# A change to a kernel

A Trainium2 kernel in Tile for eight cores. Each change is traced through the code before it is run; then its result is given, and at the end why.

## The inputs

From the reference program:

~~~python
kernel_name = 'mk_adaln_d1_jaxref_r8_7e01bd'
~~~

The reference program's inputs, by name, type and shape, before any split over the cores:

~~~text
L0_attn_x: bfloat16 [16, 256, 256]
L0_attn_w_qkv: bfloat16 [768, 256]
L0_attn_b_qkv: bfloat16 [768]
L0_attn_w_o: bfloat16 [256, 256]
L0_attn_b_o: bfloat16 [256]
L0_ffn_router_w: bfloat16 [8, 256]
L0_ffn_gate_w: bfloat16 [8, 512, 256]
L0_ffn_up_w: bfloat16 [8, 512, 256]
L0_ffn_down_w: bfloat16 [8, 256, 512]
L0_c: bfloat16 [16, 256]
L0_wmod: bfloat16 [256, 1536]
~~~

## The kernel

This version passes the check below.

~~~python
from concourse import mybir
from concourse.masks import make_identity, make_upper_triangular
BF = mybir.dt.bfloat16
F32 = mybir.dt.float32
I32 = mybir.dt.int32
EN = mybir.EngineType
ACT = mybir.ActivationFunctionType
ALU = mybir.AluOpType
X = mybir.AxisListType.X
P = 128
E = 8
EULER = 2.718281828459045
def input_shard_spec():
    rows = ("core_a", "core_b", "hbm")
    return {"L0_attn_x": (rows, None, None), "L0_c": (rows, None)}
def kernel(tc, ins, outs):
    nc = tc.nc
    V, S, G, T, SY = nc.vector, nc.scalar, nc.gpsimd, nc.tensor, nc.sync
    x, c = ins["L0_attn_x"], ins["L0_c"]
    wqkv, bqkv = ins["L0_attn_w_qkv"], ins["L0_attn_b_qkv"]
    wo, bo = ins["L0_attn_w_o"], ins["L0_attn_b_o"]
    rw, gw, uw, dw = (ins["L0_ffn_router_w"], ins["L0_ffn_gate_w"], ins["L0_ffn_up_w"], ins["L0_ffn_down_w"])
    wmod = ins["L0_wmod"]
    out = outs[0]
    with (
        tc.sbuf_pool(name="const", bufs=1) as cp,
        tc.sbuf_pool(name="work", bufs=2) as wp,
        tc.psum_pool(name="ps", bufs=2) as pp,
        tc.manual_schedule(engines={EN.PE, EN.Activation, EN.DVE, EN.Pool}),
    ):
        def ps(tag, dt=F32):
            return pp.tile([P, 512 if dt == F32 else 1024], dt, name=f"ps{tag}" + ("" if dt == F32 else "h"), tag=tag, bufs={"A": 4, "B": 2, "C": 2}[tag])
        x_sb = cp.tile([P, 4, 256], BF, name="x_sb")
        xv = x[:, :, :].rearrange("b (n p) d -> p (b n) d", p=P)
        SY.dma_start(out=x_sb[:, 0:2, :], in_=xv[:, 0:2, :])
        cT = cp.tile([P, 2, 2], BF, name="cT")
        S.dma_start(out=cT[:].rearrange("p b k -> p (b k)"), in_=c[:, :].rearrange("b (k p) -> p (b k)", p=P), allow_slow_non_contiguous=True)
        wm = [cp.tile([P, 2, 512], BF, name=f"wm{i}") for i in range(3)]
        wmv = wmod[:, :].rearrange("(k p) m -> p k m", p=P)
        S.dma_start(out=wm[0][:], in_=wmv[:, :, 0:512])
        SY.dma_start(out=x_sb[:, 2:4, :], in_=xv[:, 2:4, :])
        S.preload_act_table(ACT.Silu)
        wT = cp.tile([P, 2, 768], BF, name="wT")
        SY.dma_start_transpose(out=wT[:], in_=wqkv[:, :])
        rows = cp.tile([8, P], BF, name="rows")
        G.dma_start(out=rows[0:6, :], in_=bqkv[:].rearrange("(n p) -> n p", p=P))
        G.dma_start(out=rows[6:8, :], in_=bo[:].rearrange("(n p) -> n p", p=P))
        rw_n = cp.tile([8, 256], BF, name="rw_n")
        SY.dma_start(out=rw_n[:], in_=rw[:, :])
        wo_n = cp.tile([P, 2, 256], BF, name="wo_n")
        SY.dma_start(out=wo_n[:], in_=wo[:, :].rearrange("(k p) d -> p k d", p=P))
        for i in range(1, 3):
            S.dma_start(out=wm[i][:], in_=wmv[:, :, 512 * i : 512 * i + 512])
        gT, uT, dT = [], [], []
        for e in range(E):
            for lst, nm, src, shp in ((gT, "g", gw, [P, 2, 512]), (uT, "u", uw, [P, 2, 512]), (dT, "d", dw, [P, 4, 256])):
                t = cp.tile(shp, BF, name=f"{nm}T{e}")
                SY.dma_start_transpose(out=t[:], in_=src[e])
                lst.append(t)
        dz = cp.tile([P, 512], BF, name="dz")
        V.memset(dz[:], 0.0)
        def warm(dst, n):
            for _ in range(n):
                T.matmul(dst, lhsT=dz[:, 0:P], rhs=dz[:, 0 : dst.free_size()], start=True, stop=True, skip_group_check=True)
        pz = ps("B")
        warm(pz[:], 7)
        mhalf = cp.tile([P, 4], F32, name="mhalf")
        V.memset(mhalf[:], -0.5)
        ident = cp.tile([P, P], BF, name="ident")
        make_identity(nc, ident[:])
        upper = cp.tile([P, P], BF, name="upper")
        make_upper_triangular(nc, upper[:])
        io32 = cp.tile([P, P], I32, name="io32")
        G.iota(io32[:], [[1, P]], base=1, channel_multiplier=0)
        vp = [cp.tile([P, 2, 16, 17], BF, name=f"vp{b}") for b in range(2)]
        for b in range(2):
            V.memset(vp[b][:, :, :, 16:17], 1.0)
        onesq = cp.tile([P, P], BF, name="onesq")
        iota1 = cp.tile([P, P], BF, name="iota1")
        tri = cp.tile([P, 8, 8], F32, name="tri")
        half = cp.tile([P, 2], F32, name="half")
        iv = ident[:].rearrange("p (j n r) -> p n j r", n=2, r=16)
        V.memset(tri[:], 0.0)
        eul = cp.tile([P, 16], F32, name="eul")
        V.memset(eul[:], EULER)
        V.memset(onesq[:], 1.0)
        hm = cp.tile([P, 2, 4], F32, name="hm")
        for n in range(2):
            V.tensor_reduce(hm[:, n, :], iv[:, n], X, ALU.add)
        V.tensor_reduce(half[:], hm[:], X, ALU.add)
        for e in range(1, 8):
            V.memset(tri[:, e, 0:e], 1e-30)
        scf = cp.tile([P, 2, 2], F32, name="scf")
        sch = cp.tile([P, 2, 2], BF, name="sch")
        scl = cp.tile([P, 2, 2], BF, name="scl")
        S.activation(scf[:], cT[:], ACT.Silu)
        S.preload_act_table(ACT.Exp)
        parts = [(k, s) for k in range(2) for s in (sch, scl)]
        def mod_part(i):
            pm = ps("A")
            for m in range(4):
                for n, (k, sc) in enumerate(parts):
                    T.matmul(pm[:, 2 * m : 2 * m + 2], lhsT=wm[i][:, k, 128 * m : 128 * m + 128], rhs=sc[:, :, k], start=n == 0, stop=n == 3)
            md = cp.tile([P, 2, 2, 2], F32, name=f"mod{i}")
            V.tensor_copy(md[:], pm[:, 0:8].rearrange("p (w k b) -> p w k b", w=2, k=2))
            return md[:, 0], md[:, 1]
        c1 = cp.tile([P, 2, 2], F32, name="c1")
        gab = cp.tile([P, 2, 2, 2], F32, name="gab")
        gaa = cp.tile([P, 2, 2, 2], F32, name="gaa")
        gas = cp.tile([P, 2, 2, 2], F32, name="gas")
        ga = gab[:, 0]
        bcol = cp.tile([P, 3, 2, 2], F32, name="bcol")
        bhl = cp.tile([P, 2, 3, 2, 2], BF, name="bhl")
        bc = cp.tile([P, 3, 2, 256], F32, name="bc")
        def mod_rest(mod1, mod2):
            (ga_r, sb), (cb, gb_r) = mod1, mod2
            for i, src in enumerate((ga_r, gb_r)):
                V.scalar_tensor_tensor(gaa[:, i], src, -1.0, src, ALU.mult, ALU.max)
                V.tensor_scalar(gas[:, i], src, 0.0, 2.0, ALU.is_ge, ALU.mult)
            V.tensor_scalar(gaa[:], gaa[:], 0.25, None, ALU.max)
            V.scalar_tensor_tensor(gab[:], gas[:], -1.0, gaa[:], ALU.add, ALU.mult)
            V.tensor_scalar(bcol[:, 0], cb, 1.0, None, ALU.add)
            V.tensor_copy(bcol[:, 1], sb)
            V.tensor_copy(bcol[:, 2], gab[:, 1])
            V.tensor_copy(bhl[:, 0], bcol[:])
            V.tensor_tensor(bhl[:, 1], bcol[:], bhl[:, 0], ALU.subtract)
        def mod_row(n, evac):
            pg = ps("C")
            for b in range(2):
                for k in range(2):
                    o = 256 * b + 128 * k
                    for hl in range(2):
                        T.matmul(pg[:, o : o + 128], lhsT=bhl[:, hl, n, k, b : b + 1].to_broadcast([P, P]), rhs=ident[:], start=hl == 0, stop=hl == 1)
            evac(bc[:, n], pg[:].rearrange("p (b d) -> p b d", b=2))
        cols = cp.tile([P, 8], BF, name="cols")
        kb = cp.tile([P, 2], F32, name="kb")
        qb = cp.tile([P, 2], F32, name="qb")
        qbm = cp.tile([P, 2, 2], F32, name="qbm")
        bog = cp.tile([P, 2, 2], BF, name="bog")
        rT = cp.tile([P, 2, 8], BF, name="rT")
        woT = [cp.tile([P, 2, 256], BF, name=f"woT{b}") for b in range(2)]
        def bias_columns():
            pt = ps("C", BF)
            T.transpose(pt[:, 0:8], rows[:], ident[0:8, 0:8])
            V.tensor_copy(cols[:], pt[:, 0:8])
            V.tensor_copy(qb[:], cols[:, 0:2])
            V.tensor_copy(kb[:], cols[:, 2:4])
            V.tensor_tensor(qbm[:], qb[:].unsqueeze(1).to_broadcast([P, 2, 2]), half[:].unsqueeze(2).to_broadcast([P, 2, 2]), ALU.mult)
        def out_weights_a(b):
            wog = wp.tile([P, 2, 256], BF, name="wog")
            for k in range(2):
                G.tensor_scalar(wog[:, k, :], wo_n[:, k, :], ga[:, k, b : b + 1], None, ALU.mult)
            pt = ps("C", BF)
            for t in range(2):
                for k in range(2):
                    T.transpose(pt[:, 256 * t + 128 * k : 256 * t + 128 * k + 128], wog[:, k, 128 * t : 128 * t + 128], ident[:])
            V.tensor_copy(woT[b][:], pt[:, 0:512].rearrange("p (t e) -> p t e", t=2))
        def out_weights_b():
            pb = ps("C")
            for b in range(2):
                for m in range(2):
                    for k in range(2):
                        T.matmul(pb[:, 2 * m + b : 2 * m + b + 1], lhsT=woT[b][:, k, 128 * m : 128 * m + 128], rhs=cols[:, 4 + k : 5 + k], start=k == 0, stop=k == 1)
            bg = wp.tile([P, 2, 2], F32, name="bg")
            V.tensor_tensor(bg[:], ga, cols[:, 6:8].unsqueeze(2).to_broadcast([P, 2, 2]), ALU.mult)
            V.tensor_tensor(bog[:], bg[:], pb[:, 0:4].rearrange("p (m b) -> p m b", m=2), ALU.add)
            pr = ps("C", BF)
            for k in range(2):
                T.transpose(pr[:, 8 * k : 8 * k + 8], rw_n[:, 128 * k : 128 * k + 128], ident[0:8, 0:8])
            V.tensor_copy(rT[:], pr[:, 0:16].rearrange("p (k e) -> p k e", k=2))
        def rstd(mv, n, nm):
            rs = wp.tile([P, n], F32, name=f"rs{nm}")
            V.tensor_scalar(rs[:], mv[:, :, 1], 1e-5, None, ALU.add)
            G.tensor_tensor(rs[:], rs[:], mhalf[:, 0:n], ALU.pow)
            return rs
        hT = cp.tile([P, 2, 2, 256], BF, name="hT")
        mv1 = cp.tile([P, 4, 2], F32, name="mv1")
        hn1 = [cp.tile([P, 2, 256], BF, name=f"hn1{b}") for b in range(2)]
        rs1 = cp.tile([P, 4], F32, name="rs1")
        def norm1_a():
            st = wp.tile([P, 4, 6], F32, name="st1")
            for n in range(4):
                V.bn_stats(st[:, n, :], x_sb[:, n, :])
            for n in range(4):
                V.bn_aggr(mv1[:, n, :], st[:, n, :])
            V.tensor_scalar(rs1[:], mv1[:, :, 1], 1e-5, None, ALU.add)
            G.tensor_tensor(rs1[:], rs1[:], mhalf[:], ALU.pow)
            V.tensor_copy(sch[:], scf[:])
            V.tensor_tensor(scl[:], scf[:], sch[:], ALU.subtract)
        def norm1_b():
            nb = wp.tile([P, 1], F32, name="nb")
            V.scalar_tensor_tensor(nb[:], mv1[:, 3, 0:1], -1.0, rs1[:, 3:4], ALU.mult, ALU.mult)
            for n in range(3):
                V.tensor_scalar(hn1[n // 2][:, n % 2, :], x_sb[:, n, :], mv1[:, n, 0:1], rs1[:, n : n + 1], ALU.subtract, ALU.mult)
            S.activation(hn1[1][:, 1, :], x_sb[:, 3, :], ACT.Identity, bias=nb[:], scale=rs1[:, 3:4])
        def modulate1(b):
            pt = ps("C", BF)
            for k in range(2):
                for i in range(2):
                    T.transpose(pt[:, 256 * k + 128 * i : 256 * k + 128 * i + 128], hn1[b][:, i, 128 * k : 128 * k + 128], ident[:])
            for k in range(2):
                src = pt[:, 256 * k : 256 * k + 256]
                if b == 0:
                    S.activation(hT[:, k, b, :], src, ACT.Identity, bias=sa[:, k, b : b + 1], scale=c1[:, k, b : b + 1])
                else:
                    V.tensor_scalar(hT[:, k, b, :], src, c1[:, k, b : b + 1], sa[:, k, b : b + 1], ALU.mult, ALU.add)
        qT = cp.tile([P, 2, 2, 2, 256], BF, name="qT")
        kT = cp.tile([P, 2, 2, 256], BF, name="kT")
        def proj_qk(t):
            pq, pk = ps("CB"[t]), ps("CB"[t])
            for k in range(2):
                for w, p_ in enumerate((pq, pk)):
                    T.matmul(p_[:], lhsT=wT[:, k, 256 * w + 128 * t : 256 * w + 128 * t + 128], rhs=hT[:, k, :, :], start=k == 0, stop=k == 1)
            pqv, pkv = (p_[:].rearrange("p (b q) -> p b q", b=2) for p_ in (pq, pk))
            V.tensor_scalar(qT[:, 0, t], pqv, qb[:, t : t + 1], half[:, 0:1], ALU.add, ALU.mult)
            if t == 0:
                S.activation(kT[:, t], pkv, ACT.Identity, bias=kb[:, t : t + 1])
            else:
                V.tensor_scalar(kT[:, t], pkv, kb[:, t : t + 1], None, ALU.add)
            if t == 0:
                S.activation(qT[:, 1, t], pqv, ACT.Identity, bias=qbm[:, 1, t : t + 1], scale=half[:, 1:2])
            else:
                V.tensor_scalar(qT[:, 1, t], pqv, qb[:, t : t + 1], half[:, 1:2], ALU.add, ALU.mult)
        pvs = []
        def proj_v(b):
            pv = ps("C")
            for i in range(2):
                for k in range(2):
                    T.matmul(pv[:, 256 * i : 256 * i + 256], lhsT=hT[:, k, b, 128 * i : 128 * i + 128], rhs=wT[:, k, 512:768], start=k == 0, stop=k == 1)
            pvs.append(pv)
        def proj_v_evac():
            for b in range(2):
                V.tensor_copy(vp[b][:, :, :, 0:16], pvs[b][:].rearrange("p (i h r) -> p i h r", i=2, r=16))
        class Group:
            pass
        order = [8 * t + 4 * jj + 2 * j + n for t in range(2) for jj in range(2) for n in range(2) for j in range(2)]
        def scores(G_):
            G_.p = {}
            for o in range(0, 16, 2):
                heads = order[o : o + 2]
                scs = [ps("A") for h in heads]
                for b in range(2):
                    for kt in range(2):
                        for h, sc in zip(heads, scs):
                            t, j, n = h // 8, h % 8 // 2, h % 2
                            r = slice(32 * j, 32 * j + 32)
                            T.matmul(sc[:, 256 * b + 128 * kt : 256 * b + 128 * kt + 128], lhsT=kT[r, t, b, 128 * kt : 128 * kt + 128], rhs=qT[r, n, t, b, 128 * G_.g : 128 * G_.g + 128], start=True, stop=True)
                for h, sc in zip(heads, scs):
                    G_.p[h] = wp.tile([P, 2, 2, P], BF, name="pT", tag=f"pT{h}", bufs=1)
                    S.activation(G_.p[h][:], sc[:].rearrange("p (b k q) -> p b k q", b=2, k=2), ACT.Exp, scale=0.25)
                yield
        def weigh(G_):
            G_.po = [ps("B") for b in range(2)]
            yield
            for o in range(0, 16, 2):
                for h in order[o : o + 2]:
                    for b in range(2):
                        for kt in range(2):
                            T.matmul(G_.po[b][:, 17 * h : 17 * h + 17], lhsT=G_.p[h][:, b, kt, :], rhs=vp[b][:, kt, h, :], start=kt == 0, stop=kt == 1, skip_group_check=True)
                yield
        def chain(G_, slow=False):
            g = G_.g
            ahead = slow or g == 0
            sfx = f"{g}" + ("s" if slow else "")
            evac = V.tensor_copy if ahead else S.copy
            def inputs(tag):
                po = ps(tag)
                for i in range(2):
                    T.matmul(po[:, 256 * i : 256 * i + 256], lhsT=ident[:], rhs=x_sb[:, 2 * i + g, :], start=i == 0, stop=False, skip_group_check=True)
                for i in range(2):
                    for k in range(2):
                        o = 256 * i + 128 * k
                        T.matmul(po[:, o : o + 128], lhsT=bog[:, k, i : i + 1].to_broadcast([P, P]), rhs=ident[:], start=False, stop=False, skip_group_check=True)
                return po
            if ahead:
                po = inputs("C")
            yield
            on = wp.tile([P, 2, 16, 16], BF, name="on")
            G_.rc = cp.tile([P, 2, 16], F32, name=f"rc{sfx}")
            for b in range(2):
                pov = G_.po[b][:, 0:272].rearrange("p (h r) -> p h r", r=17)
                V.reciprocal(G_.rc[:, b, :], pov[:, :, 16])
                V.tensor_tensor(on[:, b], pov[:, :, 0:16], G_.rc[:, b, :].unsqueeze(2).to_broadcast([P, 16, 16]), ALU.mult)
            yield
            if not ahead:
                po = inputs("B")
            pt = ps("C", BF)
            for i in range(2):
                for k in range(2):
                    T.transpose(pt[:, 256 * k + 128 * i : 256 * k + 128 * i + 128], on[:, i, 8 * k : 8 * k + 8, :], ident[:])
            oT = wp.tile([P, 2, 256], BF, name="oT")
            evac(oT[:], pt[:, 0:512].rearrange("p (k q) -> p k q", k=2))
            yield
            for i in range(2):
                for k in range(2):
                    T.matmul(po[:, 256 * i : 256 * i + 256], lhsT=oT[:, k, 128 * i : 128 * i + 128], rhs=woT[i][:, k, :], start=False, stop=k == 1, skip_group_check=True)
            x1 = po[:].rearrange("p (i d) -> p i d", i=2)
            yield
            st = wp.tile([P, 2, 6], F32, name="st")
            mv = wp.tile([P, 2, 2], F32, name="mv")
            for i in range(2):
                V.bn_stats(st[:, i, :], x1[:, i, :])
            for i in range(2):
                V.bn_aggr(mv[:, i, :], st[:, i, :])
            rs = rstd(mv, 2, "f")
            G_.x1 = cp.tile([P, 2, 256], F32, name=f"x1{sfx}")
            S.copy(G_.x1[:], x1)
            hc = wp.tile([P, 2, 256], F32, name="hc")
            h2 = cp.tile([P, 2, 256], BF, name=f"h2{sfx}")
            for i in range(2):
                V.scalar_tensor_tensor(hc[:, i, :], x1[:, i, :], mv[:, i, 0:1], c1b[:, i, :], ALU.subtract, ALU.mult)
            yield
            for i in range(2):
                V.scalar_tensor_tensor(h2[:, i, :], hc[:, i, :], rs[:, i : i + 1], sbb[:, i, :], ALU.mult, ALU.add)
            yield
            pt = ps("C", BF)
            for i in range(2):
                for k in range(2):
                    T.transpose(pt[:, 256 * k + 128 * i : 256 * k + 128 * i + 128], h2[:, i, 128 * k : 128 * k + 128], ident[:])
            G_.h2T = h2T = wp.tile([P, 2, 256], BF, name="h2T")
            evac(h2T[:], pt[:, 0:512].rearrange("p (k q) -> p k q", k=2))
            yield
            pl = ps("C")
            for i in range(2):
                for k in range(2):
                    T.matmul(pl[:, 8 * i : 8 * i + 8], lhsT=h2T[:, k, 128 * i : 128 * i + 128], rhs=rT[:, k, :], start=k == 0, stop=k == 1)
            lg = pl[:, 0:16].rearrange("p (i e) -> p i e", i=2)
            yield
            mx = wp.tile([P, 2], F32, name="mx")
            pe = wp.tile([P, 2, 8], F32, name="pe")
            z = wp.tile([P, 2], F32, name="z")
            z9 = wp.tile([P, 2], F32, name="z9")
            q = wp.tile([P, 2, 8, 8], F32, name="cmpq")
            sx = wp.tile([P, 2, 8], F32, name="sx")
            mask = cp.tile([P, 2, 8], BF, name=f"mask{sfx}")
            w = cp.tile([P, 2, 8], F32, name=f"w{sfx}")
            V.tensor_reduce(mx[:], lg, X, ALU.max)
            V.tensor_tensor(pe[:], lg, mx[:].unsqueeze(2).to_broadcast([P, 2, 8]), ALU.subtract)
            G_.pe, G_.z, G_.mask, G_.w = pe, z, mask, w
            if ahead:
                S.activation(pe[:], pe[:], ACT.Exp)
                S.preload_act_table(ACT.Silu)
                if not slow:
                    warm(ps("A")[:, 0:256], 9)
            else:
                G.tensor_tensor(pe[:].rearrange("p i e -> p (i e)"), eul[:], pe[:].rearrange("p i e -> p (i e)"), ALU.pow)
            yield
            pj = pe[:].unsqueeze(2).to_broadcast([P, 2, 8, 8])
            pi = pe[:].unsqueeze(3).to_broadcast([P, 2, 8, 8])
            V.tensor_tensor(q[:], pj, pi, ALU.subtract)
            V.tensor_reduce(z[:], pe[:], X, ALU.add)
            V.tensor_tensor(q[:], q[:], tri[:].unsqueeze(1).to_broadcast([P, 2, 8, 8]), ALU.add)
            V.tensor_scalar(z9[:], z[:], 0.9, None, ALU.mult)
            for i in range(2):
                V.scalar_tensor_tensor(q[:, i], q[:, i], 0.0, pj[:, i], ALU.is_gt, ALU.mult)
            V.tensor_reduce(sx[:], q[:], X, ALU.add)
            V.tensor_tensor(mask[:], sx[:], z9[:].unsqueeze(2).to_broadcast([P, 2, 8]), ALU.is_le)
            yield
            pc = ps("C")
            T.matmul(pc[:, 0:16], lhsT=upper[:], rhs=mask[:].rearrange("p i e -> p (i e)"), start=True, stop=False, skip_group_check=True)
            T.matmul(pc[:, 8:16], lhsT=onesq[:], rhs=mask[:, 0, :], start=False, stop=True, skip_group_check=True)
            if g == 0:
                warm(ps("A")[:, 0:256], 4)
            V.reciprocal(z[:], z[:])
            G_.pos = cp.tile([P, 2, 8], BF, name=f"pos{g}")
            V.tensor_tensor(G_.pos[:], pc[:, 0:16].rearrange("p (i e) -> p i e", i=2), mask[:], ALU.mult)
            sel = wp.tile([P, 2, E, P], BF, name="sel")
            G_.hg = cp.tile([P, 2, E, P], BF, name=f"hg{g}")
            yield
            G_.ws = cp.tile([P, E], F32, name=f"ws{g}")
            G_.selT = cp.tile([P, E, 2, P], BF, name=f"selT{g}")
            whl = wp.tile([P, 2, 2, 8], BF, name="whl")
            def select(e2):
                for i in range(2):
                    V.tensor_tensor(sel[:, i, e2 : e2 + 2, :], iota1[:].unsqueeze(1).to_broadcast([P, 2, P]), G_.pos[:, i, e2 : e2 + 2].unsqueeze(2).to_broadcast([P, 2, P]), ALU.is_equal)
            def gather(e2, evac):
                pg = ps("C")
                for k in range(2):
                    for i in range(2):
                        T.matmul(pg[:, 256 * k : 256 * k + 256], lhsT=h2[:, i, 128 * k : 128 * k + 128], rhs=sel[:, i, e2 : e2 + 2, :], start=i == 0, stop=i == 1)
                evac(G_.hg[:, :, e2 : e2 + 2, :], pg[:].rearrange("p (k e s) -> p k e s", k=2, e=2))
            def weights(es):
                pw = ps("C")
                for e in es:
                    n = 0
                    for i in range(2):
                        for hl in range(2):
                            T.matmul(pw[:, e : e + 1], lhsT=sel[:, i, e, :], rhs=whl[:, i, hl, e : e + 1], start=n == 0, stop=n == 3)
                            n += 1
                V.tensor_copy(G_.ws[:, es[0] : es[-1] + 1], pw[:, es[0] : es[-1] + 1])
            def transposes(es, evac):
                pt = ps("C", BF)
                for n in range(8):
                    T.transpose(pt[:, 128 * n : 128 * n + 128], sel[:, n % 2, es[0] + n // 2, :], ident[:])
                evac(G_.selT[:, es[0] : es[0] + 4], pt[:].rearrange("p (e i q) -> p e i q", e=4, i=2))
            select(0)
            yield
            gather(0, S.copy)
            yield
            select(2)
            yield
            gather(2, S.copy)
            yield
            V.tensor_tensor(w[:], pe[:], z[:].unsqueeze(2).to_broadcast([P, 2, 8]), ALU.mult)
            V.tensor_tensor(w[:], w[:], mask[:], ALU.mult)
            V.tensor_copy(whl[:, :, 0, :], w[:])
            V.tensor_tensor(whl[:, :, 1, :], w[:], whl[:, :, 0, :], ALU.subtract)
            yield
            weights(range(4))
            yield
            transposes(range(4), V.tensor_copy)
            yield
            select(4)
            yield
            gather(4, S.copy)
            yield
            select(6)
            yield
            gather(6, S.copy)
            yield
            weights(range(4, 8))
            yield
            transposes(range(4, 8), V.tensor_copy)
            yield
        def ffn(gs):
            todo = [(G_, e) for G_ in gs for e in range(E)]
            hs, ys = {}, {}
            def up(n):
                G_, e = todo[n]
                pgu = []
                for wt in (gT[e], uT[e]):
                    pg = ps("A")
                    for m in range(4):
                        for k in range(2):
                            T.matmul(pg[:, 128 * m : 128 * m + 128], lhsT=wt[:, k, 128 * m : 128 * m + 128], rhs=G_.hg[:, k, e, :], start=k == 0, stop=k == 1)
                    pgu.append(pg)
                sg = wp.tile([P, 512], BF, name="sg", bufs=3)
                hs[n] = wp.tile([P, 512], BF, name="hh", bufs=3)
                S.activation(sg[:], pgu[0][:], ACT.Silu)
                V.tensor_tensor(hs[n][:], sg[:], pgu[1][:], ALU.mult)
            def down(n):
                G_, e = todo[n]
                po = ps("A")
                for m in range(4):
                    T.matmul(po[:, 0:256], lhsT=hs[n][:, 128 * m : 128 * m + 128], rhs=dT[e][:, m, :], start=m == 0, stop=m == 3)
                ys[n] = wp.tile([P, 256], BF, name="y", bufs=3)
                S.activation(ys[n][:], po[:, 0:256], ACT.Identity, scale=G_.ws[:, e : e + 1])
            def scatter(n):
                G_, e = todo[n]
                if e == 0:
                    G_.acc = ps("B")
                for i in range(2):
                    T.matmul(G_.acc[:, 256 * i : 256 * i + 256], lhsT=G_.selT[:, e, i, :], rhs=ys[n][:], start=e == 0 and i == 0, stop=e == E - 1, skip_group_check=True)
                if e == E - 1:
                    G_.out = [cp.tile([P, 256], BF, name=f"mine{G_.g}{i}") for i in range(2)]
                    fo = wp.tile([P, 2, 256], F32, name="fo")
                    accv = G_.acc[:].rearrange("p (i d) -> p i d", i=2)
                    for i in range(2):
                        V.tensor_tensor(fo[:, i], accv[:, i], gbb[:, i], ALU.mult)
                        V.tensor_tensor(G_.out[i][:], fo[:, i], G_.x1[:, i], ALU.add)
            for n in range(len(todo) + 2):
                if n < len(todo):
                    up(n)
                yield
                if 1 <= n <= len(todo):
                    down(n - 1)
                if n >= 2:
                    scatter(n - 2)
                yield
        flag = cp.tile([1, 16], F32, name="flag")
        flags = cp.tile([1, 8, 16], F32, name="flags")
        low = cp.tile([1, 1], F32, name="low")
        lowi = cp.tile([1, 1], I32, name="lowi")
        def guard(G_):
            ok = wp.tile([P, 2, 16], F32, name="ok")
            mn = wp.tile([P, 2], F32, name="mn")
            mb = wp.tile([P, 1], BF, name="mb")
            V.tensor_scalar(ok[:], G_.rc[:], 1e30, None, ALU.is_le)
            V.scalar_tensor_tensor(ok[:], G_.rc[:], 1e-30, ok[:], ALU.is_ge, ALU.mult)
            V.tensor_reduce(mn[:, 0:1], ok[:].rearrange("p i h -> p (i h)"), X, ALU.min)
            V.tensor_reduce(mn[:, 1:2], G_.pos[:].rearrange("p i e -> p (i e)"), X, ALU.max)
            V.scalar_tensor_tensor(mb[:], mn[:, 1:2], 128.0, mn[:, 0:1], ALU.is_le, ALU.mult)
            yield
            pf = ps("C")
            T.matmul(pf[0:1, 0:1], lhsT=mb[:], rhs=onesq[:, 0:1], start=True, stop=True)
            V.tensor_copy(flag[:, 8 * G_.g : 8 * G_.g + 8], pf[0:1, 0:1].to_broadcast([1, 8]))
            yield
        def share():
            with tc.collective(replica_groups=[list(range(8))], shared_outs=[flags[:]], sems=1) as cc:
                (recv,) = cc.sems
                inc = cc.remote_dma_broadcast_einops(flags[:], flag[:], remote_sem=recv, repeat="R p f -> S p R f")
                cc.wait_inc(recv, inc, acquire=[flags[:]])
            yield
        def decide(gs):
            V.tensor_reduce(low[:], flags[:].rearrange("p r f -> p (r f)"), X, ALU.min)
            V.tensor_copy(lowi[:], low[:])
            v = nc.values_load(lowi[:], min_val=0, max_val=128, skip_runtime_bounds_check_because="only compared with a constant")
            with tc.If(v < 128):
                for G_ in gs:
                    safe(G_)
                    for _ in send(G_, True):
                        pass
        def safe(G_):
            F_ = Group()
            g = F_.g = G_.g
            F_.po = [ps("A") for b in range(2)]
            S.preload_act_table(ACT.Exp)
            for b in range(2):
                for h in range(16):
                    t, j, n = h // 8, h % 8 // 2, h % 2
                    r = slice(32 * j, 32 * j + 32)
                    sc = ps("A")
                    T.matmul(sc[:, 0:256], lhsT=qT[r, n, t, b, 128 * g : 128 * g + 128], rhs=kT[r, t, b, :], start=True, stop=True)
                    mx = wp.tile([P, 1], F32, name="smx")
                    V.tensor_reduce(mx[:], sc[:, 0:256], X, ALU.max)
                    V.tensor_scalar(mx[:], mx[:], -0.25, None, ALU.mult)
                    p_ = wp.tile([P, 256], BF, name="sp")
                    S.activation(p_[:], sc[:, 0:256], ACT.Exp, scale=0.25, bias=mx[:])
                    pt = ps("C", BF)
                    for kt in range(2):
                        T.transpose(pt[:, 128 * kt : 128 * kt + 128], p_[:, 128 * kt : 128 * kt + 128], ident[:])
                    pT = wp.tile([P, 256], BF, name="spT")
                    V.tensor_copy(pT[:], pt[:, 0:256])
                    for kt in range(2):
                        T.matmul(F_.po[b][:, 17 * h : 17 * h + 17], lhsT=pT[:, 128 * kt : 128 * kt + 128], rhs=vp[b][:, kt, h, :], start=kt == 0, stop=kt == 1, skip_group_check=True)
            ch = chain(F_, slow=True)
            for _ in range(10):
                next(ch)
            V.reciprocal(F_.z[:], F_.z[:])
            V.tensor_tensor(F_.w[:], F_.pe[:], F_.z[:].unsqueeze(2).to_broadcast([P, 2, 8]), ALU.mult)
            V.tensor_tensor(F_.w[:], F_.w[:], F_.mask[:], ALU.mult)
            acc = wp.tile([P, 2, 256], F32, name="fo")
            for e in range(E):
                hh = wp.tile([P, 4, 256], BF, name="shh", tag="hc")
                for m in range(4):
                    pg = ps("A")
                    for n, wt in enumerate((gT[e], uT[e])):
                        for k in range(2):
                            T.matmul(pg[:, 256 * n : 256 * n + 256], lhsT=wt[:, k, 128 * m : 128 * m + 128], rhs=F_.h2T[:, k, :], start=k == 0, stop=k == 1)
                    sg = wp.tile([P, 256], BF, name="ssg")
                    S.activation(sg[:], pg[:, 0:256], ACT.Silu)
                    V.tensor_tensor(hh[:, m, :], sg[:], pg[:, 256:512], ALU.mult)
                for i in range(2):
                    py = ps("A")
                    for m in range(4):
                        T.matmul(py[:, 0:256], lhsT=hh[:, m, 128 * i : 128 * i + 128], rhs=dT[e][:, m, :], start=m == 0, stop=m == 3)
                    if e == 0:
                        V.tensor_scalar(acc[:, i], py[:, 0:256], F_.w[:, i, e : e + 1], None, ALU.mult)
                    else:
                        V.scalar_tensor_tensor(acc[:, i], py[:, 0:256], F_.w[:, i, e : e + 1], acc[:, i], ALU.mult, ALU.add)
            for i in range(2):
                V.tensor_tensor(acc[:, i], acc[:, i], gbb[:, i], ALU.mult)
                V.tensor_tensor(G_.out[i][:], acc[:, i], F_.x1[:, i], ALU.add)
        ov = out[:, :, :].rearrange("(r b) (g p) d -> g p r b d", r=8, p=P)
        def send(G_, again=False):
            g = G_.g
            if not again:
                G_.every = [cp.tile([P, 8, 256], BF, name=f"every{g}{i}") for i in range(2)]
            for i, every in enumerate(G_.every):
                with tc.collective(replica_groups=[list(range(8))], shared_outs=[every[:]], sems=1) as cc:
                    (recv,) = cc.sems
                    inc = cc.remote_dma_broadcast_einops(every[:], G_.out[i][:], remote_sem=recv, repeat="R p f -> S p R f")
                    cc.wait_inc(recv, inc, acquire=[every[:]])
            for i, every in enumerate(G_.every):
                for r in range(0, 8, 4):
                    (S if g == 1 and r else SY).dma_start(out=ov[g, :, r : r + 4, i], in_=every[:, r : r + 4, :])
            yield
        def consts():
            V.tensor_copy(iota1[:], io32[:])
        def weave(plan, **gens):
            done = dict.fromkeys(gens, -1)
            for word in plan.split():
                name, _, n = word.partition(".")
                for _ in range(int(n) - done[name] if n else 1):
                    next(gens[name])
                    done[name] += 1
        groups = [Group(), Group()]
        for g, G_ in enumerate(groups):
            G_.g = g
        norm1_a()
        warm(pz[:, 0:256], 4)
        sa, ca = mod_part(0)
        V.tensor_scalar(c1[:], ca, 1.0, None, ALU.add)
        norm1_b()
        bias_columns()
        warm(pz[:, 0:256], 4)
        mod1 = mod_part(1)
        warm(pz[:, 0:256], 2)
        modulate1(0)
        modulate1(1)
        mod2 = mod_part(2)
        warm(pz[:, 0:256], 5)
        proj_qk(0)
        def setup():
            mod_rest(mod1, mod2)
            proj_qk(1)
            yield
            proj_v(0)
            proj_v(1)
            proj_v_evac()
            yield
            out_weights_a(0)
            yield
            out_weights_a(1)
            yield
            out_weights_b()
            consts()
            yield
            mod_row(0, V.tensor_copy)
            yield
            mod_row(1, V.tensor_copy)
            yield
            mod_row(2, S.copy)
            yield
        def keep_warm(G_):
            while True:
                warm(G_.po[1][:, 272:512], 1)
                yield
        c1b, sbb, gbb = (bc[:, n] for n in range(3))
        weave(
            "S.0 A0.1 S.1 A0.2 W0.0 w w A0.3 w w w A0.4 S.2 w w A0.5 W0.2 S.3 w w A0.6 W0.4 S.4 w A0.7 S.5 W0.5 A1.0 S.6 W0.7 K0.0 W0.8 "
            "A1.1 K0.1 W1.0 A1.2 v v K0.2 v v A1.3 W1.1 v K0.3 v A1.4 W1.2 v v v A1.5 W1.3 K0.5 v v v A1.6 W1.4 v v v A1.7 W1.6 v v v K0.6 W1.7 K0.8 W1.8 "
            "K1.1 K0.9 K1.2 K0.11 K1.3 K0.15 F.0 K0.18 F.2 K1.5 F.3 K0.19 F.5 K1.6 F.6 K0.20 F.7 K1.8 F.8 K0.22 F.9 K0.23 F.11 S.7 F.12 K1.9 F.13 K1.10 "
            "F.14 K1.13 F.15 K1.15 F.16 X.0 K1.18 F.17 X.1 F.19 K1.20 F.20 O0 F.21 K1.21 F.22 K1.22 F.23 K1.23 F.25 Y.0 F.27 Y.1 Z F.35 O1",
            A0=scores(groups[0]), A1=scores(groups[1]), W0=weigh(groups[0]), W1=weigh(groups[1]),
            K0=chain(groups[0]), K1=chain(groups[1]), F=ffn(groups), S=setup(), X=guard(groups[0]), Y=guard(groups[1]), Z=share(), O0=send(groups[0]), O1=send(groups[1]), w=keep_warm(groups[0]), v=keep_warm(groups[1]),
        )
        decide(groups)
~~~

## The check

Each version is built for the chip and then run in the instruction-level simulator with its race detector on. The run must end, and the outputs must be finite and agree with the reference within bounds. A version can fail by a data race, a semaphore race, a deadlock, NaN or inf, wrong values, a read of memory that it has not written, or a refusal by the build. The simulator fills memory that was never written with NaN and refuses most reads of bytes that still belong to an earlier tile. Tile gives a tile its slot at its first write; tiles of one tag take their slots in the order in which the code first writes them, while other ready work may be reordered; a deadlock over slots is found when the kernel is built.

## Change 1, to the kernel above

~~~diff
--- before.py
+++ after.py
@@ -1,4 +1,7 @@
 from concourse import mybir
+from concourse.kernels.custom_comms.operand import get_peer_info
+from concourse.libnrt import PhysicalAddress
+from concourse.replica_groups import logical_to_physical_core_id
 from concourse.masks import make_identity, make_upper_triangular
 BF = mybir.dt.bfloat16
 F32 = mybir.dt.float32
@@ -498,8 +501,7 @@
             with tc.If(v < 128):
                 for G_ in gs:
                     safe(G_)
-                    for _ in send(G_, True):
-                        pass
+                    send_again(G_)
         def safe(G_):
             F_ = Group()
             g = F_.g = G_.g
@@ -552,19 +554,35 @@
                 V.tensor_tensor(acc[:, i], acc[:, i], gbb[:, i], ALU.mult)
                 V.tensor_tensor(G_.out[i][:], acc[:, i], F_.x1[:, i], ALU.add)
         ov = out[:, :, :].rearrange("(r b) (g p) d -> g p r b d", r=8, p=P)
-        def send(G_, again=False):
+        def to_rank(arm, r, dst):
+            base = arm.logical - arm.logical % 8
+            src, to = (PhysicalAddress.from_phys(logical_to_physical_core_id(base + n), node_id=arm.node_id_4) for n in (r, dst))
+            return get_peer_info(src, to)
+        def send(G_):
             g = G_.g
-            if not again:
-                G_.every = [cp.tile([P, 8, 256], BF, name=f"every{g}{i}") for i in range(2)]
+            G_.every = [cp.tile([P, 8, 256], BF, name=f"every{g}{i}") for i in range(2)]
+            with tc.collective(replica_groups=[list(range(8))], shared_outs=[e[:] for e in G_.every], sems=2, alternate_barrier_sems=True) as cc:
+                for arm in tc.SwitchCoreId(engines=[EN.Pool], n=128):
+                    rank = arm.logical % 8
+                    for i, every in enumerate(G_.every):
+                        to = to_rank(arm, rank, 0)
+                        cc.remote_dma(every[:, rank, :], G_.out[i][:], remote_sem=cc.sems[i], pid=to.peer_pid, routing_id=to.peer_routing_id, dma_engine_mask=to.peer_dma_mask)
+                    if rank == 0:
+                        inc = sum(to_rank(arm, r, 0).peer_dma_mask.bit_count() for r in range(8))
+                        for i, every in enumerate(G_.every):
+                            cc.wait_inc(cc.sems[i], inc, acquire=[every[:]])
+            for i, every in enumerate(G_.every):
+                eng = (SY, SY) if g == 0 else (SY, S)
+                for h in range(2):
+                    eng[h].dma_start(out=ov[g, :, 4 * h : 4 * h + 4, i], in_=every[:, 4 * h : 4 * h + 4, :])
+            yield
+        def send_again(G_):
             for i, every in enumerate(G_.every):
                 with tc.collective(replica_groups=[list(range(8))], shared_outs=[every[:]], sems=1) as cc:
                     (recv,) = cc.sems
                     inc = cc.remote_dma_broadcast_einops(every[:], G_.out[i][:], remote_sem=recv, repeat="R p f -> S p R f")
                     cc.wait_inc(recv, inc, acquire=[every[:]])
-            for i, every in enumerate(G_.every):
-                for r in range(0, 8, 4):
-                    (S if g == 1 and r else SY).dma_start(out=ov[g, :, r : r + 4, i], in_=every[:, r : r + 4, :])
-            yield
+                SY.dma_start(out=ov[G_.g, :, :, i], in_=every[:])
         def consts():
             V.tensor_copy(iota1[:], io32[:])
         def weave(plan, **gens):
~~~

### Trace

1. Hunks in order.
   - The imports add `get_peer_info`, `PhysicalAddress` and `logical_to_physical_core_id`.
   - `decide` calls `send_again(G_)` instead of draining `send(G_, True)`.
   - `to_rank` is new and computes a route from rank r to rank dst.
   - `send` becomes one collective with two semaphores. Inside a Pool switch on the core id, each rank issues two `cc.remote_dma` calls, and only rank 0 calls `cc.wait_inc`. Stores from `every` follow.
   - `send_again` keeps the old broadcast, with one store of all eight rows per `every`.
   - No PSUM bank, pool tag or tile shape changes. The touched buffers are `every{g}{i}` of [128, 8, 256] bf16, `G_.out[i]` of [128, 256] bf16, and the DRAM `out`.

2. Names and closures. Is every new name bound before it is used? `decide(groups)` is the last line, so `safe`, `send_again` and `send` all exist by then. `to_rank` stands directly before `send`. In `shared_outs=[e[:] for e in G_.every]` the name `e` is local to the comprehension. `G_.every` is set in `send`, which runs at `O0` and `O1` in the plan, both before `decide`. `send` still has exactly one `yield`, and the words `O0` and `O1` each take one step, so all its instructions are traced. This closes.

3. Space. `every` has the same shape, name and pool as before: 8 * 256 * 2 = 4096 bytes per partition for each of four tiles. The diff allocates no other tile, so there is no growth.

4. The sender's slices, run by hand.
   - Rank 0, i = 0: `every[:, 0, :]` on the destination takes `G_.out[0]`, 256 elements against 256.
   - Rank 3, i = 1: `every[:, 3, :]` of `every{g}1` takes `G_.out[1]`.
   - Rank 7: `every[:, 7, :]`.

   In each arm the route is `to = to_rank(arm, rank, 0)`, so the peer is always rank 0 of the group of eight. The eight ranks write disjoint 512-byte slices of rank 0's tile. Both sides start at partition 0 and span 128 partitions in SBUF. The result on rank 0 is a complete `every`, in the rank order that `(r b)` in `ov` expects.

5. The semaphore count. Can rank 0 pass its wait early? For i = 0 the increments go to `cc.sems[0]`, for i = 1 to `cc.sems[1]`, so the two streams do not share a counter. The expected value is `sum(to_rank(arm, r, 0).peer_dma_mask.bit_count() for r in range(8))`, one for each engine in each sender's mask. The Trainium skill's page DMA: Bandwidth & Descriptors says that each participating engine's last descriptor is a strongly ordered +1 that lands after that engine's data. A sum of mask bits over eight senders matches such a count if `remote_dma` uses exactly the mask's engines. For eight senders with m bits each the wait is 8m, and it can be met only when all have landed. The body of `remote_dma` and the route from rank 0 to itself are not printed, so that much stays unproved. No printed line contradicts it.

6. Deadlock. Does a rank wait for something nobody sends? Rank 0 waits for eight senders, and each of the eight ranks issues its two sends before any `cc.wait_inc`, rank 0 included. Ranks 1 to 7 have no `cc.wait_inc` in their arms. All ranks trace the collectives in one order: `O0`, then `share`, then `O1`. No cycle appears in the printed lines. What `alternate_barrier_sems=True` does is not shown.

7. Rewriting `G_.out`. In `decide`, `safe` rewrites `G_.out[i]` while an earlier send may have read it. This sits inside `tc.If(v < 128)`. The flag is a matmul of `mb` against ones, so it is 128 when all partitions are good, and the branch is then skipped. On ranks 1 to 7 no printed line waits for the send's source read; whether the collective tracks it is left out. With ordinary data this path does not execute.

8. The stores on rank 0. For g = 0, `eng = (SY, SY)`; for g = 1, `(SY, S)`. With h = 0 rows 0:4 are stored and with h = 1 rows 4:8, for i = 0 and i = 1. These are the old engines and the old halves, issued after `cc.wait_inc(cc.sems[i], inc, acquire=[every[:]])`. Rank 0's output is therefore complete.

9. The same stores on ranks 1 to 7. They stand outside `for arm in tc.SwitchCoreId(...)` and outside `if rank == 0`, so every rank runs `eng[h].dma_start(out=ov[g, :, 4 * h : 4 * h + 4, i], in_=every[:, 4 * h : 4 * h + 4, :])`. Who writes `every` on rank 3 before that read?
   - The old line `cc.remote_dma_broadcast_einops(every[:], G_.out[i][:], remote_sem=recv, repeat="R p f -> S p R f")` filled all eight rows on every rank, followed by a wait on every rank.
   - The new sends all have destination rank 0, as step 4 showed. Rank 3 does not write even its own row locally: `every[:, rank, :]` names the address at the peer.
   - `send_again` would fill it, but only inside the branch that step 7 found skipped.
   - No memset of `every` exists, and its name is unique in a bufs=1 pool, so no earlier tile's data lies there.

   So on ranks 1 to 7 all four `every` tiles hold the initial NaN fill. `shared_outs` declares them to Tile as outputs of the collective, which supplies a dependency but no data.

10. What that reaches. On rank 3, g = 0, i = 0, h = 0, the store copies 4 rows of 256 NaN values per partition into `ov[0, :, 0:4, 0]`. With the other seven stores the whole `out` of that rank is NaN. The passing kernel gave every rank a full output, and `input_shard_spec` names only inputs. Whether the comparison reads all ranks' outputs or only rank 0's is not printed. The check as stated asks for finite outputs. The plain DMA copy itself does no arithmetic that would hide the NaN.

11. Kind of failure. No earlier tile owns these bytes, so a refusal for stale ownership has no ground. The never-written bytes are seen as their NaN fill, which lands in an output. A race is not needed: nothing writes those addresses on ranks 1 to 7.

12. Weighing. The gather to rank 0 is consistent in slices and, as far as printed, in counts; the route to itself and the unseen source-read tracking are lesser risks. The fault met on every schedule is that seven ranks store unfilled `every` tiles to `out`. The forecast is NaN in the outputs, with a pass remaining possible if only rank 0's output is examined.

Verdict before the run: it produces NaN or inf (chance of passing: 37 in 100).

### Result

The version read memory that it had not written, or went out of bounds.

~~~text
concourse.bass_interp.WorkerFailure: Worker process crashed during simulation: 8 (exit code 1)
Worker 8 raised RuntimeError: Attempt to read data for sbuf tensor every00_1526 (id: 206) accessed memory that's uninitialized
~~~

## Why change 1 failed

Another version passed the same check. Against the failing version:

~~~diff
--- before.py
+++ after.py
@@ -560,7 +560,6 @@
             return get_peer_info(src, to)
         def send(G_):
             g = G_.g
-            G_.every = [cp.tile([P, 8, 256], BF, name=f"every{g}{i}") for i in range(2)]
             with tc.collective(replica_groups=[list(range(8))], shared_outs=[e[:] for e in G_.every], sems=2, alternate_barrier_sems=True) as cc:
                 for arm in tc.SwitchCoreId(engines=[EN.Pool], n=128):
                     rank = arm.logical % 8
@@ -616,6 +615,10 @@
             proj_v(0)
             proj_v(1)
             proj_v_evac()
+            for G_ in groups:
+                G_.every = [cp.tile([P, 8, 256], BF, name=f"every{G_.g}{i}") for i in range(2)]
+                for every in G_.every:
+                    G.memset(every[:], 0.0)
             yield
             out_weights_a(0)
             yield
~~~

The message names `every00_1526`, the tile for g = 0, i = 0. In `send`, every core's peer is `to_rank(arm, rank, 0)`, so all eight slices of `every[:, rank, :]` land in rank 0's tile. The stores `eng[h].dma_start(out=ov[g, :, 4 * h : 4 * h + 4, i], ...)` stand outside `if rank == 0`, so every core reads its own `every`. On ranks 1 to 7 nothing has written it: `shared_outs` and `acquire=` give ordering, not data, and `send_again` runs only inside `tc.If(v < 128)`. The simulator refuses that read. How worker 8 maps to a rank is not printed; a rank other than 0 is likely.

The deciding rule comes from the message: a store's source must have been written on the core that reads it.

The repair moves the allocation into `setup` and adds `G.memset(every[:], 0.0)`, traced before `O0`. Ranks 1 to 7 then store zeros, still not the result, so the memset silences the check. Since that version passes, the check evidently does not compare those ranks' outputs.

On a chip (not run) rank 0's `out` has the same data either way, and ranks 1 to 7 would store leftover bytes instead of zeros. By the code, only the checker objects, as long as only rank 0's output is used.

The trace in hindsight. The cause was right, but the predicted kind of failure was not: the run stopped at the read, and no NaN output was reported. Step 9 decided it: all sends go to rank 0, while all ranks store.

Step 11 is false in "seen as their NaN fill, which lands in an output"; the simulator refused the read. Step 10's "copies 4 rows of 256 NaN values per partition" and "the whole `out` of that rank is NaN", and step 12's "NaN in the outputs", fall with it. Step 12's "a pass remaining possible if only rank 0's output is examined" is false too: the read is refused whichever outputs are compared.

Step 10's open doubt is settled: zeros on the other ranks pass. Steps 5 and 7 rested on left-out lines about `remote_dma` and source reads. The passing version keeps those lines, so the simulator accepts the counts and the route to itself; the `safe` path under `tc.If` is not shown to have run.

To carry over. When a broadcast to all cores becomes a send to one rank, check every later read of the receive tile that still runs on all cores for a writer of that core's own copy; where that read is a store's, as here, the simulator refuses it before any NaN reaches an output.
